# A change to a kernel

A Trainium2 kernel in raw Bass. Each change is traced through the code before it is run; then its result is given, and at the end why.

## The inputs

The reference program's inputs, by name, type and shape:

~~~text
x: float32 [4, 128, 64, 64]
L0_conv_g_w: float32 [64, 128]
L0_conv_g_b: float32 [64]
L0_conv_theta_w: float32 [64, 128]
L0_conv_theta_b: float32 [64]
L0_conv_phi_w: float32 [64, 128]
L0_conv_phi_b: float32 [64]
L0_conv_W_w: float32 [128, 64]
L0_conv_W_b: float32 [128]
L1_conv_Wq: float32 [128, 128]
L1_conv_bq: float32 [128]
L1_conv_Wk: float32 [128, 128]
L1_conv_bk: float32 [128]
L1_conv_Wv: float32 [128, 128]
L1_conv_bv: float32 [128]
~~~

## The kernel

This version passes the check below. Parts that the changes do not touch are left out, as marked.

~~~python
from contextlib import ExitStack
import concourse.bass as bass
from concourse import mybir
ALU = mybir.AluOpType
ACT = mybir.ActivationFunctionType
AX = mybir.AxisListType
F32 = mybir.dt.float32
F32R = mybir.dt.float32r
P = 128
QB = 512
KT = 128
TPG = 2
GC = TPG * QB
SUB = QB // P
# ... lines 15 to 18 left out
HI_SLOTS = (2, 3, 0, 1)
LAG = 3
BATCH = 2
# ... lines 22 to 32 stand in the diff
TAKE_AT = 3
FOLD_AT = {None: (None, None), 0: (1, 1), 1: (3, 2)}
DEN_AT = 5
RDEN_AT, RDEN_AT_PAIRS = 8, 9
OUT_AT, OUT_AT_PAIRS = 10, 11
# ... lines 38 to 42 left out
NEXT_Q_AT, NEXT_Q_AT_PAIRS = 14, 15
DIAG_AT = 14
ROW_AT = 15
K_LO_AT = 12
V_LO_AT = 13
WHOLE_CHUNK = 1
WHOLE = (2, 3)
HALVED = tuple(s for s in range(16) if s not in WHOLE)
# ... lines 51 to 56 stand in the diff
        self.t, self.layer, self.b, self.keys = t, layer, b, keys
        self.prev, self.prev_nth, self.prev_b = prev, prev_nth, prev_b
        self.prepares, self.made, self.made_keys = prepares, made, made_keys
        self.prepared_before, self.nxt = prepared_before, nxt
        self.opening, self.late_values = opening, late_values
class Step:
    def __init__(self, stage, i, i_known, blocks):
        self.stage, self.layer, self.b, self.i, self.i_known = stage, stage.layer, stage.b, i, i_known
        self.parity = i_known % 2
        self.g = stage.t * blocks + i
        self.nth = self.b * blocks + i
        self.opens = i_known == 0
        self.prev = stage.prev if self.opens else self.layer
        self.prev_nth = stage.prev_nth if self.opens else self.nth - 1
        self.prev_b = stage.prev_b if self.opens else self.b
        self.prev_i = blocks - 1 if self.opens else i - 1
        last = i_known == blocks - 1
        self.nxt = self.layer if not last else stage.nxt[0] if stage.nxt else None
        self.nxt_b = self.b if not last else stage.nxt[1] if stage.nxt else None
# ... lines 76 to 83 stand in the diff
            self.next_q = (self.layer, self.b, i + 2)
        elif stage.nxt:
            self.next_q = (stage.nxt[0], stage.nxt[1], i_known + 2 - blocks)
# ... lines 87 to 89 left out
def build(nc, x, consts, out):
    B, C, N = x.shape
    IC = P // 2
    assert C == P and 2 * IC == P and N % (2 * QB) == 0
    BLOCKS = N // QB
    TILES = N // KT
    GROUPS = TILES // TPG
    PIECES = SUB * BLOCKS
    PAIRS = PIECES // 2
# ... lines 99 to 105 stand in the diff
    SCALES = (1.0, float(C) ** -0.5)
    X_PARTS = 4
    pieces = [(t, c) for c in range(BLOCKS) for t in range(SUB)]
    pairs = [(t, c) for c in range(BLOCKS // 2) for t in range(SUB)]
    with ExitStack() as ctx:
        def sb(name, shape, dt=F32):
            return ctx.enter_context(nc.sbuf_tensor(name, shape, dt))
        def sem(name):
            return ctx.enter_context(nc.semaphore(name))
        mid = nc.dram_tensor("mid", [B, C, N], F32, kind="Internal").ap()
        scores = ctx.enter_context(nc.psum_tensor("scores", [P, 2, GC], F32))
        rough = ctx.enter_context(nc.psum_tensor("rough", [P, GC], F32))
        acc_out = ctx.enter_context(nc.psum_tensor("acc_out", [P, 2, QB], F32))
        query_max = rough[:, 0:SUB]
        keys_a = [sb(f"keys_a{n}", [P, N], F32R) for n in range(2)]
# ... lines 121 to 132 left out
        qry_a = sb("qry_a", [P, 2, QB], F32R)
        qry_b = sb("qry_b", [P, 2, QB], F32R)
        whole = sb("whole", [P, QB])
        probs_at = nc.sbuf_base
        probs = sb("probs", [P, P_BUFS, GC])
        sb("p_hi_tail", [P, len(HI_SLOTS) - SHARED_BUFS, GC], F32R)
        p_hi = nc.alloc_sbuf_tensor_at("p_hi", [P, len(HI_SLOTS), GC], F32R,
# ... lines 140 to 146 stand in the diff
        total = sb("total", [P, QB])
        o_sb = sb("o_sb", [P, QB])
        rparts = sb("rparts", [P, 2, SUB], F32R)
        rdiag = sb("rdiag", [P, 2, QB], F32R)
        result = sb("result", [P, QB])
        const_sb = sb("const_sb", [P, sum(w for _, w in CONST_PARTS)])
        part, at = {}, 0
        for name, width in CONST_PARTS:
            part[name] = const_sb[:, at:at + width]
            at += width
# ... lines 157 to 163 left out
        TH_B, PHI_B, OUT_B, Q_B, K_B, V_B, K_S = (vec[:, i:i + 1] for i in range(7))
# ... lines 165 to 180 left out
        p_q, h_q, l_q = sem("p_q"), sem("h_q"), sem("l_q")
        p_phi, h_phi, l_phi = sem("p_phi"), sem("h_phi"), sem("l_phi")
        p_g, h_g = sem("p_g"), sem("h_g")
        h_k, l_k = sem("h_k"), sem("l_k")
# ... lines 185 to 190 stand in the diff
        s_qmax = sem("s_qmax")
        s_diag = sem("s_diag")
        s_row = sem("s_row")
# ... lines 194 to 203 left out
        s_fold = sem("s_fold")
        s_seed = sem("s_seed")
        s_sent = [sem(f"s_sent_{n}") for n in range(TPG)]
# ... lines 207 to 217 left out
        def cols(t, i, n=QB):
            return t[:, bass.ds(i * n, n)] if not isinstance(i, int) else t[:, i * n:(i + 1) * n]
# ... lines 220 to 223 left out
        def held(c):
            return cols((g_vals, hold)[c // 4], c % 4)
        def rd(ap):
            return ap.bitcast(F32)
# ... lines 228 to 232 left out
        def run_all(eng, block):
            last = BLOCKS - 1
            run_stage(eng, Stage(0, 0, 0, keys=0, prepares="phi", made=1, made_keys=1, nxt=(0, 1, 1), opening=True), block)
            run_stage(eng, Stage(1, 0, 1, keys=1, prev=0, prev_nth=last, prev_b=0, prepares="kv", made=0,
                                 made_keys=0, prepared_before="phi", nxt=(1, 0, 0)), block)
            for b in range(B - 2):
                run_stage(eng, Stage(2 * b + 2, 1, b, keys=0, prev=0, prev_nth=(b + 1) * BLOCKS + last, prev_b=b + 1,
                                     prepares="phi", made=b + 2, made_keys=1, prepared_before="kv",
                                     nxt=(0, b + 2, 1)), block)
                run_stage(eng, Stage(2 * b + 3, 0, b + 2, keys=1, prev=1, prev_nth=b * BLOCKS + last,
                                     prev_b=b, prepares="kv", made=b + 1, made_keys=0, prepared_before="phi",
                                     nxt=(1, b + 1, 0)), block)
            run_stage(eng, Stage(2 * B - 2, 1, B - 2, keys=0, prev=0, prev_nth=(B - 1) * BLOCKS + last, prev_b=B - 1,
                                 prepares="late", made=B - 1, made_keys=1, prepared_before="kv",
                                 nxt=(1, B - 1, 1)), block)
            run_stage(eng, Stage(2 * B - 1, 1, B - 1, keys=1, prev=1, prev_nth=(B - 2) * BLOCKS + last, prev_b=B - 2,
# ... lines 249 to 253 left out
        def used(g, s):
            return g * GROUPS + s + 1 + P_BUFS
        def added(nth, s):
            return nth * ADDS + max(ADDED_0.index(s), 1) + P_BUFS
        def joined(nth):
            return nth * ADDS + ADDS + P_BUFS
        def sent_0(nth, s):
            return 16 * (nth * len(SENT_0) + SENT_0.index(s) + 1)
        def summed_0(eng, nth, s):
            if s == SEED_0:
                eng.wait_ge(s_copied, 16 * nth + 16)
            elif s in SENT_0:
# ... lines 266 to 270 left out
        def sent(nth, s):
            return 16 * (nth * len(SENT) // TPG + (s - SENT[0]) // TPG + 1)
# ... lines 273 to 276 left out
        def whole_of(g, s):
            return g * GROUPS + s + 3
        def summed(eng, nth, s):
            if s < 2 * SEEDS:
                eng.wait_ge(s_seed, seeded(nth, s))
            else:
                eng.wait_ge(s_sent[s % TPG], sent(nth, s))
        def probs_free_0(eng, st, s):
# ... lines 285 to 287 left out
            elif st.prev == 0:
                eng.wait_ge(s_used, used(st.g - 1, s + P_BUFS))
                summed_0(eng, st.prev_nth, s + P_BUFS)
            elif st.prev == 1 and s < SHARP_BUFS:
                eng.wait_ge(s_p_lo, halved(st.prev_nth, GROUPS - SHARP_BUFS + s))
                summed(eng, st.prev_nth, GROUPS - SHARP_BUFS + s)
            elif st.prev == 1:
                eng.wait_ge(s_used, used(st.g - 1, s + P_BUFS))
        def probs_free_1(eng, st, s):
            if s >= SHARP_BUFS or st.prev == 1:
                nth, g, last = st.nth, st.g, s - SHARP_BUFS
                if last < 0:
                    nth, g, last = st.prev_nth, st.g - 1, last + GROUPS
# ... lines 301 to 303 left out
                    eng.wait_ge(s_p_lo, halved(nth, last))
                summed(eng, nth, last)
            else:
# ... lines 307 to 317 stand in the diff
            if layer == 0:
                eng.wait_ge(s_plus, added(nth, GROUPS - 1))
# ... lines 320 to 323 left out
            else:
                eng.wait_ge(s_sent[0], sent(nth, GROUPS - 2))
                eng.wait_ge(s_sent[1], sent(nth, GROUPS - 1))
# ... lines 327 to 330 left out
            eng.tensor_tensor(total[:], *halves, ALU.add).then_inc(s_fold, 1)
        def add(eng, st, s):
            if s in ADDED_0[1:]:
                eng.wait_ge(s_whole, whole_of(st.g, s))
# ... lines 335 to 340 stand in the diff
                eng.wait_ge(s_plus, added(st.nth, ADDED_0[ADDED_0.index(s) - 1]))
                eng.tensor_tensor(sums[:], sums[:], probs[:, slot(st, s)], ALU.add).then_inc(s_plus, 1)
# ... lines 343 to 349 stand in the diff
            return cols(rough, m % 2)
        rough_pair = rough[:].rearrange("p (h c) -> p h c", c=QB)
        pair_banks = (rough_pair, acc_out[:])
        def half(h):
            return slice(h * IC, (h + 1) * IC)
        def tiles_of_half(src, h):
            return src.rearrange("p (a h k) -> p a h k", h=TPG, k=KT)[:, :, h]
# ... lines 357 to 363 stand in the diff
            early = sum(w for _, w in CONST_PARTS[:FIRST_CONSTS])
            sp.dma_start(const_sb[:, 0:early], consts[:, 0:early]).then_inc(s_const, 16)
            for k in range(X_PARTS):
                sp.dma_start(probs[:, k], cols(x[0], k, GC)).then_inc(s_x0[k], 16)
                if k == 1:
                    sp.dma_start(const_sb[:, early:], consts[:, early:]).then_inc(s_late_const, 16)
            def load_q(g, layer, b, i):
# ... lines 371 to 374 left out
                sp.dma_start(x_q[:], cols(image((x, mid)[layer], b), i)).then_inc(s_xq, 16)
            def load_residual(g, layer, b, i):
                sp.wait_ge(s_done, g + 2)
                settle(sp)
                sp.dma_start(x_res[:], cols(image((x, mid)[layer], b), i)).then_inc(s_xres, 16)
            def store_mid(b, i):
                settle(sp)
                sp.dma_start(cols(image(mid, b), i), mid_new[:]).then_inc(s_mid, 16)
            def store_out(b, i):
                settle(sp)
                sp.dma_start(cols(image(out, b), i), result[:]).then_inc(s_stored, 16)
            def load_kv(st, layer, c):
# ... lines 387 to 389 left out
                sp.dma_start(x_kv[:], cols(image((x, mid)[layer], st.stage.made), c)).then_inc(s_xkv, 16)
# ... lines 391 to 396 left out
            def load_prep(st):
                kind, made = st.stage.prepares, st.stage.made
                if kind is None:
                    return
                if st.stage.opening:
                    if st.opens:
                        sp.wait_ge(l_phi, BLOCKS + 1)
                        load_kv(st, 0, 0)
                    elif st.i_known < BLOCKS - 1:
                        phi_read(BLOCKS + st.i + 1)
                        load_kv(st, 0, st.i + 1)
                else:
                    if not st.opens:
                        (phi_read if kind == "phi" else kv_read)(made * BLOCKS + st.i)
                    elif st.stage.prepared_before == "kv":
# ... lines 412 to 415 left out
            def copy_probs(st):
                sp.wait_ge(s_whole, whole_of(st.g, SEED_0))
                if st.prev == 0:
                    sp.wait_ge(s_plus, joined(st.prev_nth))
                elif st.prev == 1:
                    sp.wait_ge(s_fold, st.g)
                settle(sp)
                sp.dma_start(sent_sums[:, 0], probs[:, slot(st, SEED_0)]).then_inc(s_copied, 16)
            def block_program(st):
                load_prep(st)
                if st.next_q:
                    load_q(st.g + 2, *st.next_q)
                if st.layer == 0:
                    copy_probs(st)
                if st.prev is not None:
                    sp.wait_ge(s_done, st.g + 2)
                    if st.prev == 1:
# ... lines 433 to 436 left out
                if st.stage.opening and st.opens:
# ... lines 438 to 446 left out
        def _(pe):
            mm = nc.tensor.matmul
            def project(place, w, src, done):
                mm(place, w, src, start=True, stop=True).then_inc(done, 1)
            def project_halves(place, src):
                for h in range(TPG):
                    last = mm(place[half(h), 0:HALF].rearrange("p (a k) -> p a k", k=KT), wt_phi[:, half(h)],
                              tiles_of_half(src, h), start=True, stop=True)
                last.then_inc(p_phi, 1)
            def project_keys(place, w, src, done):
                width = w.shape[1]
                for k in range(TPC):
                    last = mm(place[:, k * width:(k + 1) * width], src[:, k * KT:(k + 1) * KT], w,
                              start=True, stop=True)
                last.then_inc(done, 1)
            def next_queries(g, layer, place):
                pe.wait_ge(s_xq, 16 * g)
                project(place, (wt_theta, wt_q)[layer], x_q[:], p_q)
# ... lines 465 to 470 stand in the diff
                    last = mm(places[:, h], qry_a[half(h), parity, t * P:(t + 1) * P], cols(keys, c)[half(h)],
                              start=True, stop=True)
                last.then_inc(s_rough, 1)
            def shift_row(g, parity):
                pe.wait_ge(s_diag, g + 1)
                pe.wait_ge(s_done, g + 1)
                mm(acc_out[:, parity], ones_r[:], diag[:, parity], start=True, stop=True).then_inc(s_row, 1)
            def score_group(st, s, between=None):
                if st.layer == 1 and s >= 2:
                    pe.wait_ge(s_shifted, shifted(st.nth, s - 2))
                elif s < 2 and st.prev == 1:
# ... lines 482 to 488 stand in the diff
                hi, lo = keys_a[st.stage.keys], keys_b[st.stage.keys]
                g, parity = st.g, st.parity
                qa, qb = qry_a[:, parity], qry_b[:, parity]
                if st.layer == 0:
                    k = slice(s * KT, (s + 1) * KT)
                    products = [(hi[:, k], qa), (lo[:, k], qa), (hi[:, k], qb)]
                    if s not in st.moved:
                        products.append((share[:], shift_rows[:, parity]))
                    for n, (keys, qry) in enumerate(products):
                        if s == 0 and n == 2:
                            pe.wait_ge(l_q, g + 1)
                        if n == 3 and between is not None:
                            between()
                        if s == 0 and n == 3:
                            pe.wait_ge(s_row_sb, g + 1)
                        for h in range(TPG):
                            last = mm(scores[:, s % 2, h * QB:(h + 1) * QB], keys[half(h)], qry[half(h)],
                                      start=n == 0, stop=n == len(products) - 1)
                    last.then_inc(s_scores, 1)
                    if s in st.moved and between is not None:
                        between()
                    return
                for h in range(TPG):
                    k = slice((s * TPG + h) * KT, (s * TPG + h + 1) * KT)
                    place = scores[:, s % 2, h * QB:(h + 1) * QB]
                    if h == 1 and between is not None:
                        between()
                    mm(place, hi[:, k], qa, start=True, stop=False)
                    mm(place, lo[:, k], qa, start=False, stop=False)
                    if s == 0 and h == 0:
                        pe.wait_ge(l_q, g + 1)
                    last = mm(place, hi[:, k], qb, start=False, stop=True)
                last.then_inc(s_scores, 1)
            def halved_values(b, first_block, g, nth, parity, s):
# ... lines 523 to 525 left out
                if first_block:
                    pe.wait_ge(l_v, v_lows(b, s // TPG))
                pe.wait_ge(s_p_lo, halved(nth, s))
                for h in range(TPG):
                    k = slice((s % TPG * TPG + h) * KT, (s % TPG * TPG + h + 1) * KT)
                    hi, lo = v_hi[:, v_chunk(s // TPG), k], v_lo[:, v_chunk(s // TPG), k]
                    at = slice(h * QB, (h + 1) * QB)
                    tile = s * TPG + h
                    mm(acc_out[:, parity], hi, hi_part(s)[:, at], start=tile == 0, stop=False)
                    mm(acc_out[:, parity], hi, p_lo[:, s % len(HI_SLOTS), at], start=False, stop=False)
                    last = mm(acc_out[:, parity], lo, hi_part(s)[:, at], start=False, stop=tile == TILES - 1)
                last.then_inc(s_used, 1)
            def value_batch(vals, g, parity, first):
# ... lines 539 to 541 left out
                for s in range(first, first + BATCH):
                    pe.wait_ge(s_whole, whole_of(g, s))
                    for h in range(TPG):
                        p = probs[:, SLOTS_0[s % P_BUFS], h * QB:(h + 1) * QB]
                        last = mm(acc_out[h * IC:(h + 1) * IC, parity], cols(vals, s * TPG + h, IC), p,
                                  start=s == 0, stop=s == GROUPS - 1)
                    last.then_inc(s_used, 1)
            def value_group(st, s):
                pe.wait_ge(s_whole, whole_of(st.g, s))
                for h in range(TPG):
                    p = probs[:, slot(st, s), h * QB:(h + 1) * QB]
                    last = mm(acc_out[:, st.parity], cols(v_vals, s % TPG * TPG + h, KT), p,
                              start=False, stop=False)
                last.then_inc(s_used, 1)
            def values(st, s):
# ... lines 557 to 567 left out
                if s > BATCH and s % BATCH == BATCH_AT and st.layer == 0:
                    value_batch(g_first if st.stage.opening else g_vals, st.g, st.parity, s - BATCH - BATCH_AT)
            def denominators(g, parity):
                pe.wait_ge(s_y, g + 1)
                pe.wait_ge(s_fold, g + 1)
                for t in range(SUB):
                    last = mm(acc_out[:, parity, 2 * t:2 * t + 2], total[:, t * P:(t + 1) * P], ones[:, 0:2],
                              start=True, stop=True)
                last.then_inc(s_den, 1)
            def reciprocal_rows(g, parity):
                pe.wait_ge(s_rdiag, 2 * g + 2)
                mm(acc_out[:, parity], ones_r[:], rdiag[:, 0], start=True, stop=False)
                mm(acc_out[:, parity], ones_r[:], rdiag[:, 1], start=False, stop=True).then_inc(s_rden, 1)
            def out_projection(g, parity):
                pe.wait_ge(s_norm, g + 1)
                mm(acc_out[:, parity], wt_out, o_sb[:], start=True, stop=True).then_inc(s_wy, 1)
            def small_products():
                pe.wait_ge(s_late_const, 16)
                mm(rough[:, QB:QB + 2], wk, ones[:, 0:2], start=True, stop=True)
                mm(rough[:, QB + 2:QB + 4], wt_out, g_bias, start=True, stop=True).then_inc(s_small, 1)
            def busy(n):
                for _ in range(n):
                    mm(scores[:, 0, 0:QB], ones[:], total[:], start=True, stop=True)
            def first_phi(c):
                if c >= 2:
                    pe.wait_ge(h_phi, c - 1)
# ... lines 594 to 600 left out
            def first_pair(m):
# ... lines 602 to 604 left out
                if t == 0:
                    pe.wait_ge(h_phi, 2 * c + 2)
                if m >= 2:
                    pe.wait_ge(s_reduced, m)
                rough_of_pair(keys_a[0], 0, pairs[m], pair_banks[m % 2])
# ... lines 610 to 617 left out
            for m in range(PAIRS):
# ... lines 619 to 622 left out
                elif kind == "g":
                    first_g(c)
                else:
                    pe.wait_ge(h_phi, BLOCKS)
# ... lines 627 to 629 left out
            pe.wait_ge(s_reduced, PAIRS + 1)
            next_queries(1, 0, rough[:, 0:QB])
            small_products()
            pe.wait_ge(s_ones, 1)
# ... lines 634 to 641 stand in the diff
                def piece():
                    nonlocal m
                    t, c = pieces[m]
                    if m == 0:
# ... lines 646 to 655 stand in the diff
                    t, c = pairs[m]
                    if m == 0:
                        pe.wait_ge(h_q, st.g + 2)
                        pe.wait_ge(l_q, st.g + 2)
                        if st.prev is None:
                            pe.wait_ge(s_diag, st.g + 1)
                    if t == 0 and st.new_keys:
                        pe.wait_ge(h_phi, st.nxt_b * BLOCKS + 2 * c + 2)
                    pe.wait_ge(s_reduced, rough_until(st.g) + m + 1)
                    rough_of_pair(keys_a[st.nxt_keys], 1 - st.parity, pairs[m], rough_pair)
                    m += 1
# ... lines 667 to 670 left out
                def project_g(c):
                    pe.wait_ge(h_phi, stage.made * BLOCKS + c + 1)
                    project_keys(free_bank, wt_g, x_kv[:], p_g)
                for s in range(GROUPS):
                    if s == 0 and st.opens and st.layer == 0 and st.prev is not None:
                        pe.wait_ge(h_g, (st.b + 1) * BLOCKS)
# ... lines 677 to 693 stand in the diff
                        if stage.prepares == "kv":
                            pe.wait_ge(h_v, stage.made * BLOCKS + st.i + 1)
                            if st.i != WHOLE_CHUNK:
                                pe.wait_ge(l_v, v_lows(stage.made, st.i))
                        if stage.opening and st.i_known < BLOCKS - 1:
                            pe.wait_ge(h_g, BLOCKS + st.i + 2)
                        if stage.prepares == "phi" and not stage.opening:
                            pe.wait_ge(h_g, stage.made * BLOCKS + st.i + 1)
# ... lines 702 to 719 stand in the diff
                    if st.layer == 0 and at[s] == 3:
                        piece()
                    if stage.opening and st.opens:
# ... lines 723 to 726 left out
                    if stage.prepares == "phi" and not (stage.opening and st.new_keys):
                        c, n = (st.i + 1, st.i + 1) if stage.opening else (st.i, st.g)
                        if s == PHI_AT[st.prev or 0]:
                            project_phi(c, n)
                        if s == G_AT[st.prev or 0]:
                            project_g(c)
                    if s == V_AT and stage.prepares in ("kv", "late"):
                        pe.wait_ge(s_xkv, 16 * st.g + 16)
                        pe.wait_ge(s_done, st.g + 2)
# ... lines 736 to 742 stand in the diff
                    for s in range(GROUPS - LAG, GROUPS):
                        halved_values(st.b, False, st.g, st.nth, st.parity, s)
                    denominators(st.g, st.parity)
# ... lines 746 to 748 left out
        def _(act):
            def copy(dst, src, bias=None, scale=1.0):
                if bias is None:
                    return nc.scalar.activation(dst, src, ACT.Copy)
                return nc.scalar.activation(dst, src, ACT.Identity, bias=bias, scale=scale)
            def scaled(dst, src, scale):
                return nc.scalar.activation(dst, src, ACT.Copy, scale=scale)
# ... lines 756 to 761 stand in the diff
                copy(cols(keys_a[keys], c, HALF), src[:, 0:HALF], PHI_B).then_inc(h_phi, 1)
            def take_g(n, vals, c, src):
                act.wait_ge(p_g, n + 1)
                copy(cols(vals, c, TPC * IC), src[:, 0:TPC * IC]).then_inc(h_g, 1)
            def make_k(n, keys, c, src):
                act.wait_ge(l_k, n + 1)
                copy(cols(keys_a[keys], c), src, K_B, K_S).then_inc(s_k_hi, 1)
                copy(whole[:], src, K_B, K_S).then_inc(h_k, 1)
            def take_v(n, c, src):
                act.wait_ge(p_v, n + 1)
                copy(v_vals[:] if c == WHOLE_CHUNK else v_hi[:, v_chunk(c)], src).then_inc(h_v, 1)
            def hold_v(n, c, src):
                act.wait_ge(p_v, n + 1)
                copy(held(c), src).then_inc(h_hold, 1)
            def move_v(g, c):
                act.wait_ge(s_used, used(g, TPG * c + 1))
                act.wait_ge(h_hold, c + 1)
                copy(v_vals[:] if c == WHOLE_CHUNK else v_hi[:, v_chunk(c)], held(c)).then_inc(h_v, 1)
            def shift_to_row(g, parity):
                act.wait_ge(s_row, g + 1)
                copy(shift_rows[:, parity], acc_out[:, parity]).then_inc(s_row_sb, 1)
            def reciprocal_diag(g, part):
                act.wait_ge(s_rparts, 2 * g + part + 1)
                for t in range(SUB):
                    last = scaled(rdiag[:, part, t * P:(t + 1) * P], idt, rd(rparts[:, part, t:t + 1]))
                last.then_inc(s_rdiag, 1)
            def take_output(g, parity):
                act.wait_ge(s_used, (g + 1) * GROUPS + P_BUFS)
                act.wait_ge(s_done, g + 2)
                copy(o_sb[:], acc_out[:, parity]).then_inc(s_y, 1)
            def probs_shifted(st, s):
                act.wait_ge(s_shifted, shifted(st.nth, s))
                place = probs[:, slot(st, s)]
                if s in HALVED:
                    ahead = len(HI_SLOTS)
                    act.wait_ge(s_used, used(st.g, s - ahead) if s >= ahead else used(st.g - 1, s + GROUPS - ahead))
                    if st.prev == 0 and HI_SLOTS[s % ahead] < SHARED_BUFS and s < P_BUFS:
                        act.wait_ge(s_plus, added(st.prev_nth, GROUPS - SHARED_BUFS + HI_SLOTS[s % ahead]))
                    nc.scalar.activation(hi_part(s), place, ACT.Exp, scale=SCALES[1])
                nc.scalar.activation(place, place, ACT.Exp, scale=SCALES[1]).then_inc(s_whole, 1)
            def probs_moved(st, s):
                act.wait_ge(s_moved, moved_until(st.g, s))
                place = probs[:, slot(st, s)]
                nc.scalar.activation(place, place, ACT.Exp, scale=SCALES[0]).then_inc(s_whole, 1)
            def probs_direct(st, s):
                act.wait_ge(s_scores, st.g * GROUPS + s + 1)
# ... lines 808 to 814 left out
            for kind, n in (("phi", 0), ("phi", 1)) + BEHIND_FIRST:
# ... lines 816 to 819 left out
                elif kind == "g":
                    act.wait_ge(p_g, n + 1)
                    copy(cols(g_first, n, TPC * IC).rearrange("p (a k) -> p a k", k=IC),
                         scores[:, n % 2, QB:GC].rearrange("p (a k) -> p a k", k=P)[:, :, IC:P]).then_inc(h_g, 1)
            shift_to_row(0, 0)
            take_q_hi(1, 0, 1, rough[:, 0:QB])
            act.wait_ge(s_vec, 2)
            def block_program(st):
                free_bank = acc_out[:, 1 - st.parity]
                stage = st.stage
                def prepare_phi(c, s, phi_at, g_at):
                    n = stage.made * BLOCKS + c
                    if s == phi_at + 1:
                        act.wait_ge(l_phi, n + 1)
                        if st.opens and not stage.opening:
# ... lines 835 to 838 left out
                def prepare_k(s):
                    if s == K_AT:
                        act.wait_ge(s_xkv, 16 * st.g + 16)
                        if st.opens and stage.prepares == "kv":
# ... lines 843 to 864 stand in the diff
                    if st.layer == 1:
                        probs_shifted(st, s)
                    if s in (DEN_AT + 1, DEN_AT + 2) and st.prev is not None:
                        reciprocal_diag(st.g - 1, s - DEN_AT - 1)
                    if stage.opening and st.opens:
                        prepare_phi(0, s, OPEN_PHI_AT, OPEN_G_AT)
                    if stage.prepares == "phi" and not (stage.opening and st.new_keys):
                        prepare_phi(st.i + 1 if stage.opening else st.i, s, PHI_AT[st.prev or 0], G_AT[st.prev or 0])
# ... lines 873 to 878 left out
                    if stage.prepares == "late" and st.new_keys and s in MOVES_AT[0]:
                        move_v(st.g, MOVES_AT[0][s])
                    if stage.late_values and st.opens and s in MOVES_AT[1]:
# ... lines 882 to 888 left out
        def _(dve):
            def reduce_piece(n, piece, src):
                t, c = piece
                dve.wait_ge(s_rough, n + 1)
                nc.vector.reduce_max(piece_max[:, t, c:c + 1], src, AX.X).then_inc(s_reduced, 1)
            def reduce_pair(n, pair, src):
                t, c = pair
                dve.wait_ge(s_rough, n + 1)
                nc.vector.reduce_max(piece_max[:, t, TPG * c:TPG * (c + 1)], src, AX.X).then_inc(s_reduced, 1)
            def split_q(g, layer, parity, src):
                dve.wait_ge(h_q, g + 1)
                nc.vector.scalar_tensor_tensor(out=qry_b[:, parity], in0=src, scalar=(TH_B, Q_B)[layer],
                                               in1=rd(qry_a[:, parity]), op0=ALU.add,
                                               op1=ALU.subtract).then_inc(l_q, 1)
            def shift(g, parity):
                dve.wait_ge(s_reduced, rough_until(g) + 1)
# ... lines 905 to 910 left out
            def shift_scores(st, s):
                dve.wait_ge(s_scores, st.g * GROUPS + s + 1)
                probs_free_1(dve, st, s)
                dve.wait_ge(s_row_sb, st.g + 1)
                nc.vector.tensor_tensor(
                    probs[:, slot(st, s)].rearrange("p (h c) -> p h c", c=QB),
                    scores[:, s % 2].rearrange("p (h c) -> p h c", c=QB),
                    rd(shift_rows[:, st.parity]).unsqueeze(1).to_broadcast([P, TPG, QB]), ALU.add).then_inc(s_shifted, 1)
            def move_scores(st, s):
                dve.wait_ge(s_scores, st.g * GROUPS + s + 1)
                probs_free_0(dve, st, s)
                dve.wait_ge(s_row_sb, st.g + 1)
                nc.vector.tensor_tensor(
                    probs[:, slot(st, s)].rearrange("p (h c) -> p h c", c=QB),
                    scores[:, s % 2].rearrange("p (h c) -> p h c", c=QB),
                    rd(shift_rows[:, st.parity]).unsqueeze(1).to_broadcast([P, TPG, QB]), ALU.add).then_inc(s_moved, 1)
            def split_v(n, c, src):
                dve.wait_ge(h_v, n + 1)
                nc.vector.tensor_tensor(v_lo[:, v_chunk(c)], src, rd(v_hi[:, v_chunk(c)]),
                                        ALU.subtract).then_inc(l_v, 1)
            def reciprocals(g, parity):
# ... lines 932 to 938 left out
                nc.vector.tensor_tensor(rparts[:, 1], rcol, rd(rparts[:, 0]), ALU.subtract).then_inc(s_rparts, 1)
# ... lines 940 to 946 left out
            def finish(layer, g, nth, parity):
                dve.wait_ge(s_xres, 16 * g + 16)
                if layer == 0:
                    dve.wait_ge(s_wy, nth + 1)
                    dve.wait_ge(s_mid, 16 * nth + 32)
                    src, dst, bias = acc_out[:, parity], mid_new[:], OUT_B
                else:
                    dve.wait_ge(s_norm, g + 1)
                    dve.wait_ge(s_stored, 16 * nth + 16)
                    src, dst, bias = acc_out[:, parity], result[:], V_B
                nc.vector.scalar_tensor_tensor(out=dst, in0=src, scalar=bias, in1=x_res[:],
# ... lines 958 to 968 left out
            for m, pair in enumerate(pairs):
                reduce_pair(m, pair, pair_banks[m % 2])
# ... lines 971 to 976 left out
            nc.vector.tensor_copy(K_S, rough[:, QB:QB + 1]).then_inc(s_vec, 1)
            nc.vector.tensor_tensor(OUT_B, rough[:, QB + 2:QB + 3], vec[:, 7:8], ALU.add).then_inc(s_vec, 1)
# ... lines 979 to 986 stand in the diff
                    if s in places:
                        reduce_pair(rough_until(st.g) + m, pairs[m], rough_pair)
                        m += 1
                for s in range(GROUPS):
                    if st.prev is not None:
# ... lines 992 to 996 left out
                    reduce(mid, s)
                    if st.prev is not None and s == FINISH_AT[st.prev]:
                        finish(*before(st))
                    if s == DIAG_AT and st.nxt is not None:
                        shift(st.g + 1, 1 - st.parity)
                    if st.layer == 1 and at[s] == 3:
# ... lines 1003 to 1009 stand in the diff
                    for _ in range(min(at[s], 2)):
                        reduce_piece(rough_until(st.g) + m, pieces[m], two_banks(m))
                        m += 1
                    if st.layer == 0 and at[s] == 3:
# ... lines 1014 to 1020 stand in the diff
                    reduce(behind_values, s)
                if st.next_q:
                    split_q(st.g + 2, st.next_q[0], st.parity, two_banks(1))
# ... lines 1024 to 1030 left out
        def _(pool):
            def lo_part(dst, w, hi, done):
                nc.gpsimd.tensor_tensor(dst, w, rd(hi), ALU.subtract).then_inc(done, 1)
            def split_phi(n, keys, c, buf):
                pool.wait_ge(h_phi, n + 1)
                lo_part(cols(keys_b[keys], c, HALF), buf[:, 0:HALF], cols(keys_a[keys], c, HALF), l_phi)
            def split_k(n, keys, c):
                pool.wait_ge(h_k, n + 1)
                lo_part(cols(keys_b[keys], c), whole[:], cols(keys_a[keys], c), l_k)
# ... lines 1040 to 1045 left out
            def seed(st, s):
                pool.wait_ge(s_whole, whole_of(st.g, s + 1))
                if st.prev is not None:
                    pool.wait_ge(s_fold, st.g)
                nc.gpsimd.tensor_tensor(sent_sums[:, s // 2], probs[:, slot(st, s)], probs[:, slot(st, s + 1)],
                                        ALU.add).then_inc(s_seed, 1)
            def send_0(st, s):
# ... lines 1053 to 1055 left out
                else:
                    pool.wait_ge(s_sent_0, sent_0(st.nth, SENT_0[SENT_0.index(s) - 1]))
                settle(pool)
                nc.gpsimd.dma_start(sent_sums[:, 0], probs[:, slot(st, s)], accum_op=ALU.add).then_inc(s_sent_0, 16)
            def send(st, s):
                pool.wait_ge(s_whole, whole_of(st.g, s))
                if s - TPG not in SENT:
                    pool.wait_ge(s_seed, seeded(st.nth, 2 * (s - SENT[0])))
                else:
                    pool.wait_ge(s_sent[s % TPG], sent(st.nth, s - TPG))
                settle(pool)
                nc.gpsimd.dma_start(sent_sums[:, s % TPG], probs[:, slot(st, s)],
                                    accum_op=ALU.add).then_inc(s_sent[s % TPG], 16)
# ... lines 1069 to 1077 stand in the diff
                    if s == FOLD_AT[st.prev][st.layer]:
                        layer, g, nth, _ = before(st)
                        fold(pool, layer, g, nth)
                    if st.layer == 0 and s in SENT_0:
                        send_0(st, s)
                    elif st.layer == 0:
# ... lines 1084 to 1090 left out
                    if stage.opening and st.opens and s == OPEN_PHI_AT + 1:
                        split_phi(BLOCKS, stage.made_keys, 0, whole)
                    if s == PHI_AT[st.prev or 0] + 1 and stage.prepares == "phi" and not (stage.opening and st.new_keys):
# ... lines 1094 to 1097 left out
                    if stage.prepares == "late" and st.new_keys and s - 1 in MOVES_AT[0]:
# ... lines 1099 to 1139 left out
~~~

## The check

Each version is built for the chip and then run in the instruction-level simulator with its race detector on. The run must end, and the outputs must be finite and agree with the reference within bounds. A version can fail by a data race, a semaphore race, a deadlock, NaN or inf, wrong values, a read of memory that it has not written, or a refusal by the build. The simulator fills memory that was never written with NaN and refuses most reads of bytes that still belong to an earlier tile.

## Change 1, to the kernel above

~~~diff
--- before.py
+++ after.py
@@ -22,11 +22,12 @@
 BATCH_AT = 1
 PIECES_AT = [[3 if s in three else 2 if s < 14 else 0 for s in range(16)]
              for three in ((6, 8, 10, 12), (7, 8, 10, 12))]
-PAIRS_AT = (((5, 11), (0, 3, 5, 7, 9, 11, 13), (1, 3, 5, 7, 9, 11, 13)),
-            ((), tuple(range(14)), (12, 13)))
+PAIRS_AT = ((5, 11), (0, 3, 5, 7, 9, 11, 13), (1, 3, 5, 7, 9, 11, 13))
+PAIRS_BEHIND_1 = ((5, 10), PAIRS_AT[1], PAIRS_AT[2])
 BEHIND_FIRST = (("g", 0), ("phi", 2), ("phi", 3), ("g", 1), ("phi", 4), ("phi", 5), ("g", 2), ("g", 3),
                 ("phi", 6), ("phi", 7), ("g", 4), ("g", 5), ("g", 6), ("g", 7), ("busy", 1), ("busy", 2))
 MOVED = (0, 1, 2, 5, 7, 9, 14, 15)
+MOVED_LAST = (0, 1, 5, 7, 9, 11, 13)
 SEED_0 = 0
 SENT_0 = (4, 8, 12)
 ADDED_0 = (1, 2, 3, 5, 6, 7, 9, 10, 11, 13, 14, 15)
@@ -51,6 +52,7 @@
 SEEDS = 2
 SEED_AT = {2: 0, 3: 2}
 SENT = tuple(range(4, 16))
+ZERO_AT = 14
 class Stage:
     def __init__(self, t, layer, b, keys, prev=None, prev_nth=None, prev_b=None, prepares=None, made=None,
                  made_keys=None, prepared_before=None, nxt=None, opening=False, late_values=False):
@@ -76,8 +78,10 @@
         self.nxt_keys = stage.keys if not last else stage.nxt[2] if stage.nxt else None
         self.new_keys = last
         self.ends = self.nxt is None
-        self.by_pair = self.nxt == 0
-        self.moved = MOVED if self.layer == 0 and self.by_pair and self.prev != 1 else ()
+        self.by_pair = self.nxt == 0 and self.layer == 0
+        self.by_piece = self.nxt is not None and not self.by_pair
+        self.padded = self.nxt == 0 and self.layer == 1
+        self.moved = MOVED if self.by_pair else MOVED_LAST if self.layer == 0 else ()
         self.groups_before = 2 * blocks * (i_known + (blocks if stage.late_values else 0))
         self.next_q = None
         if i_known < blocks - 2:
@@ -99,7 +103,7 @@
     HALF = QB // 2
     assert all(GROUPS == len(a) and sum(a) == PIECES for a in PIECES_AT)
     assert BLOCKS == 8 and LAG == 3 and GROUPS == 2 * P_BUFS
-    assert all(sum(len(a) for a in places) == PAIRS for places in PAIRS_AT)
+    assert all(sum(len(a) for a in places) == PAIRS for places in (PAIRS_AT, PAIRS_BEHIND_1))
     ADDS = len(ADDED_0)
     assert sorted((SEED_0,) + SENT_0 + ADDED_0) == list(range(GROUPS))
     TPC = QB // KT
@@ -140,7 +144,9 @@
                                        offset=probs_at + (P_BUFS - SHARED_BUFS) * GC * 4)
         diag = sb("diag", [P, 2, QB], F32R)
         piece_max = sb("piece_max", [P, SUB, BLOCKS])
+        sums_at = nc.sbuf_base
         sums = sb("sums", [P, GC])
+        qry_pad = nc.alloc_sbuf_tensor_at("qry_pad", [P, TPG, QB], F32R, offset=sums_at)
         sent_sums = sb("sent_sums", [P, TPG, GC])
         shift_rows = sb("shift_rows", [P, 2, QB], F32R)
         share = sb("share", [P, KT], F32R)
@@ -185,6 +191,8 @@
         s_k_hi = sem("s_k_hi")
         p_v, h_v, l_v = sem("p_v"), sem("h_v"), sem("l_v")
         s_p_lo = sem("s_p_lo")
+        s_zero = sem("s_zero")
+        h_pad = sem("h_pad")
         s_settled = {nc.gpsimd: sem("s_settled_pool"), nc.sync: sem("s_settled_sp")}
         s_rough = sem("s_rough")
         s_reduced = sem("s_reduced")
@@ -307,11 +315,13 @@
                 last = P_BUFS + SLOTS_0.index(s)
                 eng.wait_ge(s_used, used(st.g - 1, last))
                 summed_0(eng, st.prev_nth, last)
-        def moves(g):
+        def moved_of(g):
             t, i = divmod(g, BLOCKS)
-            return layer_of(t) == 0 and not (t >= 3 and i == 0) and not (t >= 1 and i == BLOCKS - 1)
+            if layer_of(t) == 1:
+                return ()
+            return MOVED_LAST if t >= 1 and i == BLOCKS - 1 else MOVED
         def moved_until(g, s):
-            return len(MOVED) * sum(moves(n) for n in range(g)) + MOVED.index(s) + 1
+            return sum(len(moved_of(n)) for n in range(g)) + moved_of(g).index(s) + 1
         def shifted(nth, s):
             return nth * GROUPS + s + 1
         def fold(eng, layer, g, nth):
@@ -335,6 +345,8 @@
             if s == ADDED_0[1]:
                 if st.prev == 0:
                     eng.wait_ge(s_fold, st.g)
+                elif st.prev == 1:
+                    eng.wait_ge(s_rough, rough_until(st.g))
                 eng.tensor_tensor(sums[:], probs[:, slot(st, ADDED_0[0])], probs[:, slot(st, s)],
                                   ALU.add).then_inc(s_plus, 1)
             elif s in ADDED_0[2:]:
@@ -343,7 +355,9 @@
         def halved(nth, s):
             return nth * len(HALVED) + HALVED.index(s) + 1
         def rden_at(st):
-            return RDEN_AT_PAIRS if st.layer == 0 and st.by_pair and st.prev == 0 else RDEN_AT
+            return RDEN_AT_PAIRS if st.by_pair and st.prev == 0 else RDEN_AT
+        def pairs_at(st):
+            return ((), (), ()) if not st.by_pair else PAIRS_BEHIND_1 if st.prev == 1 else PAIRS_AT
         def before(st):
             return st.prev, st.g - 1, st.prev_nth, 1 - st.parity
         def two_banks(m):
@@ -357,7 +371,12 @@
         def layer_of(t):
             return 0 if t < 2 else 1 if t == 2 * B - 1 else 1 - t % 2
         def rough_until(g):
-            return sum((PAIRS, PIECES)[layer_of(n // BLOCKS)] for n in range(g + 1))
+            return sum((PAIRS, PIECES)[layer_of(n // BLOCKS) or padded_queries(n)] for n in range(g + 1))
+        def padded_queries(g):
+            t, i = divmod(g, BLOCKS)
+            return layer_of(t) == 0 and t >= 2 and i == 0
+        def pads_until(g):
+            return TPG * sum(padded_queries(n) for n in range(g + 1))
         block = ctx.enter_context(nc.Block())
         @block.sync
         def _(sp):
@@ -465,6 +484,10 @@
             def rough_piece(keys, parity, piece, place):
                 t, c = piece
                 mm(place, qry_a[:, parity, t * P:(t + 1) * P], cols(keys, c), start=True, stop=True).then_inc(s_rough, 1)
+            def padded_piece(keys, piece, place):
+                t, c = piece
+                mm(place, qry_pad[:, c % TPG, t * P:(t + 1) * P], cols(keys, c // TPG), start=True,
+                   stop=True).then_inc(s_rough, 1)
             def rough_of_pair(keys, parity, pair, places):
                 t, c = pair
                 for h in range(TPG):
@@ -482,7 +505,7 @@
                     pe.wait_ge(s_shifted, shifted(st.prev_nth, GROUPS + s - 2))
                 elif s - 2 in st.moved:
                     pe.wait_ge(s_moved, moved_until(st.g, s - 2))
-                elif s < 2 and st.prev == 0 and moves(st.g - 1) and GROUPS + s - 2 in MOVED:
+                elif s < 2 and st.prev == 0 and GROUPS + s - 2 in moved_of(st.g - 1):
                     pe.wait_ge(s_moved, moved_until(st.g - 1, GROUPS + s - 2))
                 else:
                     pe.wait_ge(s_whole, whole_of(st.g, s - 2))
@@ -634,8 +657,8 @@
             pe.wait_ge(h_g, BLOCKS)
             pe.wait_ge(l_phi, BLOCKS + 1)
             def block_program(st):
-                at = PIECES_AT[st.layer] if st.nxt == 1 else [0] * GROUPS
-                mid, before_values, behind_values = PAIRS_AT[st.layer] if st.by_pair else ((), (), ())
+                at = PIECES_AT[st.layer] if st.by_piece else [0] * GROUPS
+                mid, before_values, behind_values = pairs_at(st)
                 free_bank = acc_out[:, 1 - st.parity]
                 stage = st.stage
                 m = 0
@@ -646,10 +669,18 @@
                         pe.wait_ge(h_q, st.g + 2)
                     if m == 1:
                         pe.wait_ge(l_q, st.g + 2)
-                    if t == 0 and st.new_keys:
+                    if m == 0 and st.padded:
+                        pe.wait_ge(s_zero, pads_until(st.g + 1) // TPG)
+                        pe.wait_ge(h_pad, pads_until(st.g + 1))
+                    if t == 0 and st.padded:
+                        pe.wait_ge(h_phi, st.nxt_b * BLOCKS + c // TPG * TPG + 2)
+                    elif t == 0 and st.new_keys:
                         pe.wait_ge(s_k_hi, st.nxt_b * BLOCKS + c + 1)
                     pe.wait_ge(s_reduced, rough_until(st.g) + max(m, 1))
-                    rough_piece(keys_a[st.nxt_keys], 1 - st.parity, pieces[m], two_banks(m))
+                    if st.padded:
+                        padded_piece(keys_a[st.nxt_keys], pieces[m], two_banks(m))
+                    else:
+                        rough_piece(keys_a[st.nxt_keys], 1 - st.parity, pieces[m], two_banks(m))
                     m += 1
                 def pair():
                     nonlocal m
@@ -677,17 +708,15 @@
                         pe.wait_ge(l_phi, (st.b + 1) * BLOCKS + 1)
                     if s == 0 and st.opens and st.layer == 1:
                         pe.wait_ge(l_k, (st.b + 1) * BLOCKS + 1)
-                    pieces_first = st.layer == 0 and st.nxt == 1 and s > 0 and s % BATCH != BATCH_AT
+                    pieces_first = st.layer == 0 and st.by_piece and s > 0 and s % BATCH != BATCH_AT
                     if pieces_first:
                         for _ in range(min(at[s], 2)):
                             piece()
-                    score_group(st, s, pair if s in mid else piece if st.layer == 1 and at[s] == 3 and st.nxt == 1 else None)
-                    if st.nxt == 1 and not pieces_first:
+                    score_group(st, s, pair if s in mid else piece if st.layer == 1 and at[s] == 3 else None)
+                    if st.by_piece and not pieces_first:
                         for _ in range(min(at[s], 2)):
                             piece()
-                    if st.layer == 1 and s in before_values:
-                        pair()
-                    if st.by_pair and st.layer == 0 and s == NEXT_Q_AT_PAIRS and st.next_q:
+                    if st.by_pair and s == NEXT_Q_AT_PAIRS and st.next_q:
                         pe.wait_ge(s_reduced, rough_until(st.g + 1) + 1)
                         next_queries(st.g + 2, st.next_q[0], two_banks(1))
                     def row():
@@ -702,18 +731,18 @@
                         if stage.prepares == "late":
                             pe.wait_ge(h_hold, st.i + 1)
                         shift_row(st.g + 1, 1 - st.parity)
-                    if s == ROW_AT and st.nxt is not None and not st.moved:
+                    if s == ROW_AT and st.nxt is not None and not st.by_pair:
                         row()
                     if st.prev is not None:
                         layer, g, nth, parity = before(st)
                         if s == DEN_AT:
                             denominators(g, parity)
-                        if layer == 0 and s == (OUT_AT_PAIRS if st.layer == 0 and st.by_pair else OUT_AT):
+                        if layer == 0 and s == (OUT_AT_PAIRS if st.by_pair else OUT_AT):
                             out_projection(g, parity)
-                    if st.layer == 0 and s in before_values:
+                    if s in before_values:
                         pair()
                     values(st, s)
-                    if s == ROW_AT and st.moved:
+                    if s == ROW_AT and st.by_pair:
                         row()
                     if s == rden_at(st) and st.prev is not None:
                         reciprocal_rows(st.g - 1, 1 - st.parity)
@@ -736,7 +765,7 @@
                         project_keys(free_bank, wt_v, x_kv[:], p_v)
                     if s in behind_values:
                         pair()
-                    if s == NEXT_Q_AT and st.next_q and not (st.by_pair and st.layer == 0):
+                    if s == NEXT_Q_AT and st.next_q and not st.by_pair:
                         pe.wait_ge(s_reduced, rough_until(st.g + 1) + 1)
                         next_queries(st.g + 2, st.next_q[0], two_banks(1))
                 if st.ends:
@@ -756,6 +785,10 @@
             def take_q_hi(g, layer, parity, src):
                 act.wait_ge(p_q, g + 1)
                 copy(qry_a[:, parity], src, (TH_B, Q_B)[layer]).then_inc(h_q, 1)
+            def pad_q(g, src):
+                act.wait_ge(s_zero, pads_until(g) // TPG)
+                for h in range(TPG):
+                    copy(qry_pad[half(h), h], src[half(h)], TH_B[half(h)]).then_inc(h_pad, 1)
             def take_phi(n, keys, c, src, buf):
                 act.wait_ge(p_phi, n + 1)
                 copy(buf[:, 0:HALF], src[:, 0:HALF], PHI_B)
@@ -843,22 +876,21 @@
                             act.wait_ge(l_phi, (stage.made + 2) * BLOCKS + 1)
                         make_k(stage.made * BLOCKS + st.i, stage.made_keys, st.i, x_kv[:])
                 for s in range(GROUPS):
-                    late_row = st.layer == 0 and st.by_pair
-                    if s == ROW_AT and st.nxt is not None and not late_row:
+                    if s == ROW_AT and st.nxt is not None and not st.by_pair:
                         shift_to_row(st.g + 1, 1 - st.parity)
                     if s == TAKE_AT and st.prev is not None:
                         layer, g, _, parity = before(st)
                         take_output(g, parity)
-                    if s in st.moved and s < GROUPS - 2:
+                    if s in st.moved and (s < GROUPS - 2 or not st.by_pair):
                         probs_moved(st, s)
                     elif st.layer == 0 and s not in st.moved:
                         probs_direct(st, s)
-                    if s == ROW_AT and late_row and not st.moved:
-                        shift_to_row(st.g + 1, 1 - st.parity)
                     if s == GROUPS - 1 and st.next_q:
                         act.wait_ge(s_scores, (st.g + 1) * GROUPS)
                         take_q_hi(st.g + 2, st.next_q[0], st.parity, two_banks(1))
-                    if s in st.moved and s == GROUPS - 1:
+                        if padded_queries(st.g + 2):
+                            pad_q(st.g + 2, two_banks(1))
+                    if st.by_pair and s == GROUPS - 1:
                         probs_moved(st, s - 1)
                         shift_to_row(st.g + 1, 1 - st.parity)
                         probs_moved(st, s)
@@ -979,8 +1011,8 @@
             dve.wait_ge(s_vec, 2)
             split_q(1, 0, 1, rough[:, 0:QB])
             def block_program(st):
-                at = PIECES_AT[st.layer] if st.nxt == 1 else [0] * GROUPS
-                mid, before_values, behind_values = PAIRS_AT[st.layer] if st.by_pair else ((), (), ())
+                at = PIECES_AT[st.layer] if st.by_piece else [0] * GROUPS
+                mid, before_values, behind_values = pairs_at(st)
                 m = 0
                 def reduce(places, s):
                     nonlocal m
@@ -1003,7 +1035,8 @@
                         reduce_piece(rough_until(st.g) + m, pieces[m], two_banks(m))
                         m += 1
                     behind_pair = s > 0 and s in before_values
-                    if s in st.moved and not behind_pair:
+                    behind_piece = st.by_piece and s % BATCH == BATCH_AT
+                    if s in st.moved and not behind_pair and not behind_piece:
                         move_scores(st, s)
                     if st.layer == 1:
                         shift_scores(st, s)
@@ -1014,7 +1047,7 @@
                         reduce_piece(rough_until(st.g) + m, pieces[m], two_banks(m))
                         m += 1
                     reduce(before_values, s)
-                    if s in st.moved and behind_pair:
+                    if s in st.moved and (behind_pair or behind_piece):
                         move_scores(st, s)
                     if s == V_LO_AT and st.stage.prepares == "kv" and st.i != WHOLE_CHUNK:
                         split_v(st.stage.made * BLOCKS + st.i, st.i, acc_out[:, 1 - st.parity])
@@ -1069,9 +1102,14 @@
             nc.gpsimd.memset(share[:].bitcast(F32), 1.0 / IC).then_inc(s_ones, 1)
             for c in range(BLOCKS):
                 split_phi(c, 0, c, (whole, x_kv)[c % 2])
+            def zero_pads(st):
+                pool.wait_ge(s_fold, st.g)
+                nc.gpsimd.memset(qry_pad[:].bitcast(F32), 0.0).then_inc(s_zero, 1)
             def block_program(st):
                 stage = st.stage
                 for s in range(GROUPS):
+                    if s == ZERO_AT and st.opens and st.layer == 1 and stage.nxt and stage.nxt[0] == 0:
+                        zero_pads(st)
                     if stage.late_values and st.opens and s - 1 in MOVES_AT[1]:
                         c = MOVES_AT[1][s - 1]
                         split_held(st.b * BLOCKS + c, c)
~~~

### Trace

1. Hunks in order.
- Constants: `PAIRS_AT` loses its layer-1 entry. `PAIRS_BEHIND_1`, `MOVED_LAST` and `ZERO_AT` are new.
- `Step`: `by_pair` narrows to layer 0 before layer 0. `by_piece` and `padded` are new, and `moved` changes.
- The assertion covers both pair schedules.
- SBUF: `qry_pad` [P,2,512] F32R is laid over `sums`.
- Semaphores: `s_zero` and `h_pad` are new.
- Counts: `moved_of`, `moved_until`, `rough_until`, `padded_queries` and `pads_until` change or appear.
- `add`: a wait on `s_rough` behind layer 1.
- Helpers: `rden_at` and `pairs_at`.
- PE: `padded_piece`, waits for pads and phi keys, layer-1 pairs replaced by pieces in the two `rough` banks, row conditions.
- ACT: `pad_q`, the row order and the moved-group order.
- DVE: `behind_piece` and the piece schedule.
- Pool: `zero_pads` at group 14.

2. Does the alias fit? `sums` has 1024 × 4 = 4096 bytes per partition. `qry_pad` has 2 × 512 × 4 = 4096 bytes at the same base. No new SBUF is consumed. The F32 memset view and the F32R Activation destinations use SBUF, legally for both engines.

3. Who owns those bytes? For the first layer-1 stage, t=2 starts at g=16. `zero_pads` waits `s_fold >= 16`, the fold of g=15, which is the last layer-0 block using `sums`. Queries for g=24 are taken in g=22. `pads_until(24)` is 2, so `pad_q` waits `s_zero >= 1`, then raises `h_pad` to 2. PE in g=23 waits for 1 and 2. The later `add` at g=24 waits `s_rough >= rough_until(24)`, which includes every padded product. Zero, query writes, product reads and sums reuse are ordered.

4. Is every pad byte written? The memset writes both halves. Copy h=0 writes partitions 0:64 of pad 0; h=1 writes 64:128 of pad 1. The opposite partitions remain zero. Thus a 128-partition product with pad c%2 selects one key half. Piece c uses column chunk c//2, giving four 512-column chunks times two halves, all eight entries in `piece_max`. No unwritten operand is found.

5. Do counters agree? `PIECES` = 4×8 = 32 and `PAIRS` = 16. At g=24, `layer_of` is 0 and `padded_queries` is true, so the index selects 32. Block 23 starts at `rough_until(23)`, makes 32 pieces, and the next block starts 32 higher. `PAIRS_BEHIND_1` has 2+7+7 = 16. These totals agree.

6. Could moved groups lose an increment? `MOVED` has eight entries and `MOVED_LAST` seven. For g=15 both `Step.moved` and `moved_of` choose seven; for g=24 both choose `MOVED`. At s=0, DVE waits `s_row_sb` and moves. At s=1 it reduces the pieces, then moves; PE has issued those pieces before asking for s=3. At s=13 the same holds. Groups 14 and 15 are direct in `MOVED_LAST`, so the next block's first two scores wait `s_whole`. That question closes.

7. Is `shift_rows` read early when s=0 is moved? PE's explicit row wait is skipped, but the first unmoved group is s=2 in `MOVED_LAST`. Its score waits for moved group 0, and DVE's move waited for `s_row_sb`. In `MOVED`, group 3 waits for moved group 1, which has the same guard. The row is ordered transitively.

8. Can padded pieces wait on keys projected later? Cumulative layer-1 pieces are 14 through s=6, 17 at 7, 20 at 8, 22 at 9 and 25 at 10. Piece 24 is `(t=0,c=6)` and waits `h_phi` for chunk 7, so at g=23 it asks for 24 during s=10. The old pair schedule asked at s=12. `PHI_AT` is in left-out lines, so this earlier demand cannot be decided and no deadlock is asserted from it.

9. Are the query accumulator reads exclusive? At g=22, `next_queries(24, ..., two_banks(1))` puts the product in bank 1 of `rough`. ACT executes `take_q_hi(...)`, whose copy ends in `.then_inc(h_q, 1)`. It immediately continues with `pad_q(st.g + 2, two_banks(1))`. The zero condition was satisfied six blocks earlier, and the two copies read partitions 0:64 and 64:128 of that bank.

10. Does DVE remain off that bank? At the end of g=22 it calls `split_q(24, ..., two_banks(1))`. Its only printed wait is `dve.wait_ge(h_q, g + 1)`, here 25. The high-part copy has just supplied it. `h_pad` does not appear in `split_q`, and `l_q` does not appear in `pad_q`. Thus DVE may read `src` while either padding copy reads the same 2 KiB bank, in the same quadrants.

11. Is read against read harmless? The Trainium skill's "PSUM — Partial Sum Buffer" says that ScalarE reading with VectorE reading in one bank and quadrant raises a collision too, and that readers may get wrong data. Before the addition, the only ACT read of this query preceded `h_q`; `split_q` followed it. The new reads fall after that release. The next overwrite is protected, since piece 0 waits `h_pad` and piece 1 waits `l_q`, but neither orders the two readers.

12. Does DVE's queue position separate them? `split_q` follows DVE's block work, whose final scores are already a condition for ACT's query copy. DVE's last shift also precedes ACT's final probability. DVE can therefore already be standing at `h_q` when ACT releases it. The overlap is natural, not dependent on an engine running a block ahead.

13. The data layout, alias lifetime and counts close. The phi timing is open on missing constants. The printed defect is the unordered ACT/DVE access to `rough` bank 1, first possible when g=22 prepares g=24. The forecast is a bank-conflict race, with some doubt over whether the check reports a pair of reads.

Verdict before the run: it fails with a data race (chance of passing: 42 in 100).

### Result

The version failed with a data race.

~~~text
PsumBankConflict: PSUM bank conflict (core 0): DVE READ(rough) and the earlier Activation READ(rough) both use PSUM bank 5, partitions 0-31, and nothing orders them: the earlier instruction is Activation instruction #806 and engine DVE is only synchronized with Activation instructions through #805.
Prior Instruction I-21027 : ACT Activation wait:S[s_zero]>=1 out=[dt.float32r@qry_pad_50_set:[[1024, 64], [1, 512]]] in=[dt.float32@rough_set+512:[[1024, 64], [1, 512]], dt.float32@const_sb_set+320:[[970, 64], [1, 1]], 1, 0] func=ActivationFunctionType.Identity  update:S[h_pad]++1
Current Instruction I-26934 : DVE TensorScalarPtr wait:S[h_q]>=25 out=[dt.float32r@qry_b_set:[[1024, 128], [1, 512]]] in=[dt.float32@rough_set+512:[[1024, 128], [1, 512]], dt.float32@const_sb_set+320:[[970, 128], [1, 1]], dt.float32@qry_a_set:[[1024, 128], [1, 512]]] op0=AluOpType.add reverse0=False op1=AluOpType.subtract reverse1=False apply_transpose=False is_tensor_scalar_addr=False is_scalar_tensor_tensor=True is_tensor_tensor_scan=False negate_second_output=False  update:S[l_q]++1
~~~

## Trying a fix

Steps 10 and 11 found this fault. PSUM bank 5 is the second bank of `rough`; the Activation read waiting `s_zero` is `pad_q` for query block 24, and the DVE read is its `split_q`, whose `h_q >= 25` leaves out `h_pad`. DVE needs that count too; waiting there keeps the ACT order unchanged.

~~~diff
--- before.py
+++ after.py
@@ -930,4 +930,6 @@
             def split_q(g, layer, parity, src):
                 dve.wait_ge(h_q, g + 1)
+                if padded_queries(g):
+                    dve.wait_ge(h_pad, pads_until(g))
                 nc.vector.scalar_tensor_tensor(out=qry_b[:, parity], in0=src, scalar=(TH_B, Q_B)[layer],
                                                in1=rd(qry_a[:, parity]), op0=ALU.add,
~~~

For g=24 `pads_until(24)` is 2, so both padding copies end before `split_q` reads the bank. Neither copy waits for `l_q`, and the zeroing waits only for an old fold, so no circular wait appears. Piece 0 already holds the next overwrite behind `h_pad`. The remaining risk is the earlier demand for projected keys in block 23, whose `PHI_AT` is left out, or another fault hidden behind this one. Chance of passing: 77 in 100.

The patched version passed the check.

The run confirms that the wait on `h_pad` orders DVE behind both padding copies, and that no second fault lay behind the first in the simulator; the patched version was not run on a chip. The patch cures the fault. It holds `split_q` for a padded block until both copies end; the two readers must not overlap, but either may go first. `pad_q` waiting for `l_q` would order them the other way; that was not run.

## Why change 1 failed

The rule that decides the case comes from the message and from the Trainium skill's "PSUM — Partial Sum Buffer": ScalarE and VectorE reading one bank and quadrant collide, reads against reads included. Before the change `h_q` was enough, because the copy that raised it was ACT's last read of the query.

A chip would be harmed whenever the reads overlap: the same page reports an error status and wrong data for this pair. This kernel was not run on one.

The trace in hindsight. The forecast was right. Steps 9 to 11 decided it, and they hold. Step 12 is weaker than it sounds: its "DVE's last shift also precedes ACT's final probability" is true, but in layer 1 the printed ACT order puts `probs_shifted(st, s)` after `pad_q`, so that clause says nothing about the pad copies. Step 8 rested on the left-out `PHI_AT`; its counts (14, 17, 20, 22, 25) recount. The patched version keeps that piece schedule, so the doubt about a deadlock is settled for the simulator. Step 3 leaned on `fold`, partly left out; the pass found no race in the alias there either.

To carry over. When a change adds a second read of a PSUM bank after the semaphore that releases another engine to that bank, check that, where the two share a bank and quadrant, something orders the new read and the other engine's access, in either direction, even if both only read.
